# A change to a kernel

A Trainium2 kernel in raw Bass. Each change is traced through the code before it is run; then its result is given, and at the end why.

## The inputs

From the reference program:

~~~python
kernel_name = 'mk_xattn_ffn_d1_seqx_r2_9a55a3'
~~~

The reference program's inputs, by name, type and shape:

~~~text
x: float32 [2, 2048, 512]
ctx_1024: float32 [2, 77, 512]
L0_xattn_Wq: float32 [512, 512]
L0_xattn_bq: float32 [512]
L0_xattn_Wk: float32 [512, 512]
L0_xattn_bk: float32 [512]
L0_xattn_Wv: float32 [512, 512]
L0_xattn_bv: float32 [512]
L0_xattn_Wo: float32 [512, 512]
L0_xattn_bo: float32 [512]
L0_ffn_Wg: float32 [512, 2048]
L0_ffn_bg: float32 [2048]
L0_ffn_Wu: float32 [512, 2048]
L0_ffn_bu: float32 [2048]
L0_ffn_Wd: float32 [2048, 512]
L0_ffn_bd: float32 [512]
L0_ffn_Wq: float32 [512, 512]
L0_ffn_keys: float32 [4, 64, 2, 64]
L0_ffn_down_embed: float32 [2048, 512]
L0_ffn_up_embed: float32 [2048, 512]
~~~

## The kernel

This version passes the check below.

~~~python
from contextlib import ExitStack
import concourse.bass as bass
from concourse import mybir
B, T, D = 2, 2048, 512
S, NH, E = 77, 16, 32
F = 2048
NEXP, H, NK, TOP = 2048, 4, 64, 8
P = 128
EPS = 1e-5
KD = D // P
FB = F // P
EB = NEXP // P
ST = 512
TT = ST // P
NST = B * T // ST
HG = P // E
SW = HG * S
NS = NH * S
NC = -(-NS // P)
VW = 3 * E
NX = NEXP // NK
RING = 3
FIRST_RETRIEVAL = 7
LEAD = 9
ROWS = 3 * D
SLOT = 2 * ROWS
EH = 8
FAR = -3.0e38
def first_head(c):
    return (P * c) // S
def last_head(c):
    return min(NH - 1, (P * c + P - 1) // S)
class Engine:
    def __init__(self, engine, sem):
        self.engine, self.sem, self.count, self.seen = engine, sem, 0, {}
    def wait(self, *tokens):
        for t in tokens:
            if t is None:
                continue
            sem, value = t
            if self.seen.get(id(sem), 0) < value:
                self.seen[id(sem)] = value
                self.engine.wait_ge(sem, value)
    def do(self, make, *tokens):
        self.wait(*tokens)
        self.count += 1
        make(self.engine).then_inc(self.sem, 1)
        return (self.sem, self.count)
    def quiet(self, make, *tokens):
        self.wait(*tokens)
        make(self.engine)
    def last(self):
        return (self.sem, self.count) if self.count else None
class Dma:
    def __init__(self, sem):
        self.sem, self.count = sem, 0
    def start(self, eng, out, in_, *tokens):
        eng.wait(*tokens)
        self.count += 16
        eng.engine.dma_start(out, in_).then_inc(self.sem, 16)
        return (self.sem, self.count)
def program(nc, x, ctx_in, aWq, abq, aWk, abk, aWv, abv, aWo, abo,
            Wg, bg, Wu, bu, Wd, bd, rWq, rkeys, down, up, out):
    f32, f32r, bf16 = mybir.dt.float32, mybir.dt.float32r, mybir.dt.bfloat16
    ALU, ACT, AX = mybir.AluOpType, mybir.ActivationFunctionType, mybir.AxisListType
    stack = ExitStack()
    with stack:
        def sb(name, shape, dt=f32):
            return stack.enter_context(nc.sbuf_tensor(name, shape, dt))
        def sem(name):
            return stack.enter_context(nc.semaphore(name))
        PE, DVE = Engine(nc.tensor, sem("s_tensor")), Engine(nc.vector, sem("s_vector"))
        ACTE, POOL = Engine(nc.scalar, sem("s_scalar")), Engine(nc.gpsimd, sem("s_pool"))
        SP = Engine(nc.sync, None)
        def dma(name):
            return Dma(sem(name))
        bank = [stack.enter_context(nc.psum_tensor(f"bank{i}", [P, 512], f32)) for i in range(8)]
        bank_free = [[] for _ in range(8)]
        def f(ap):
            return ap.bitcast(f32)
        def take_bank(*banks):
            for b in banks:
                PE.wait(*bank_free[b])
                bank_free[b] = []
        def mm(o, l, r, first, final, loose=False):
            PE.quiet(lambda e: e.matmul(o, l, r, start=first, stop=final, skip_group_check=loose))
        def mm_end(o, l, r, first, final, *tokens, loose=False):
            return PE.do(lambda e: e.matmul(o, l, r, start=first, stop=final, skip_group_check=loose), *tokens)
        def three(o, lH, lL, rH, rL, first, final, loose=False):
            mm(o, lH, rH, first, False, loose=loose)
            mm(o, lH, rL, False, False, loose=loose)
            return mm_end(o, lL, rH, False, final, loose=loose)
        def flip(b, col, src, *tokens, rows=P, cols=P):
            return PE.do(lambda e: e.transpose(bank[b][0:cols, col:col + rows], src, ident[0:rows, 0:rows]),
                         *tokens)
        def part(src, high, low, *tokens, col=None):
            if col is None:
                th = ACTE.do(lambda e: e.activation(high, src, ACT.Copy), *tokens)
                tl = DVE.do(lambda e: e.tensor_tensor(low, src, f(high), ALU.subtract), th)
            else:
                th = ACTE.do(lambda e: e.activation(high, src, ACT.Identity, bias=col), *tokens)
                tl = DVE.do(lambda e: e.scalar_tensor_tensor(low, src, col, f(high), ALU.add, ALU.subtract), th)
            return th, tl
        kv_dram = nc.dram_tensor("kv_scratch", (B, P, 2 * NS + 2 * NC * VW), f32).ap()
        wq_dram = nc.dram_tensor("wq_scratch", (KD, P, 2, KD, P), f32).ap()
        wo_dram = nc.dram_tensor("wo_scratch", (P, 2 * KD * D), f32).ap()
        w2_dram = nc.dram_tensor("w2_scratch", (P, 2 * KD * D), f32).ap()
        mlp_dram = nc.dram_tensor("mlp_scratch", (FB, P, SLOT), f32).ap()
        exp_dram = nc.dram_tensor("expert_scratch", (EB, P, 4 * D), f32).ap()
        x1_dram = nc.dram_tensor("x1_scratch", (2, P, TT, D), f32).ap()
        ident = sb("ident", [P, P])
        bias_col = sb("bias_col", [P, 2 * KD + 2 * FB])
        bo_row, bd_row = sb("bo_row", [P, D]), sb("bd_row", [P, D])
        iota = sb("iota", [P, NK])
        rank_code = sb("rank_code", [P, TOP])
        t_id0 = POOL.do(lambda e: e.memset(ident[:, :], 0.0))
        t_id = POOL.do(lambda e: e.affine_select(out=ident[:, :], in_=ident[:, :], compare_op=ALU.not_equal,
                                                 fill=1.0, base=0, pattern=[[-1, P]], channel_multiplier=1), t_id0)
        POOL.do(lambda e: e.iota(iota[:, :], pattern=[[1, NK]], base=0, channel_multiplier=0,
                                 allow_small_or_imprecise_dtypes=True))
        POOL.do(lambda e: e.iota(rank_code[:, :], pattern=[[1, TOP]], base=-TOP, channel_multiplier=0,
                                 allow_small_or_imprecise_dtypes=True))
        early = ExitStack()
        def tmp(name, shape, dt=f32):
            return early.enter_context(nc.sbuf_tensor(name, shape, dt))
        d_const, d_kv, d_image = dma("s_const"), dma("s_kv"), dma("s_image")
        d_pieces, d_ctx, d_keys = dma("s_pieces"), dma("s_ctx"), dma("s_keys")
        mats = {"k": aWk, "v": aWv, "q": aWq, "o": aWo, "2": rWq}
        wraw = {n: tmp(f"raw_{n}", [P, KD, D]) for n in mats}
        d_mat = {n: dma(f"s_raw_{n}") for n in mats}
        braw = tmp("braw", [P, P])
        bv_row = tmp("bv_row", [P, D])
        craw = tmp("craw", [P, B, D])
        t_c = d_ctx.start(SP, craw[0:S, :, :], ctx_in.rearrange("b s d -> s b d"))
        t_mat = {"k": d_mat["k"].start(SP, wraw["k"][:, :, :], aWk.rearrange("(k p) n -> p k n", p=P))}
        nb = 2 * KD + 2 * FB
        at = 0
        for src, n in ((abq, KD), (abk, KD), (bg, FB), (bu, FB)):
            d_const.start(SP, braw[at:at + n, :], src.rearrange("(n p) -> n p", p=P))
            at += n
        for dst, src in ((bo_row, abo), (bd_row, bd), (bv_row, abv)):
            t_b = d_const.start(SP, dst[:, :], src.unsqueeze(0).to_broadcast([P, D]))
        for n in ("v", "q", "o", "2"):
            t_mat[n] = d_mat[n].start(SP, wraw[n][:, :, :], mats[n].rearrange("(k p) n -> p k n", p=P))
        kblk = tmp("kblk", [P, KD * P])
        keyT = tmp("keyT", [P, KD * P])
        rqT = tmp("rqT", [P, 2, KD * P])
        wkvT = tmp("wkvT", [P, 2, KD, D])
        cT = tmp("cT", [P, B, KD * S])
        vrow = tmp("vrow", [P, B, D])
        kbd = tmp("kbd", [P, NS])
        vexp = tmp("vexp", [P, NC * VW])
        kbdH, kbdL = tmp("kbdH", [P, NS], f32r), tmp("kbdL", [P, NS], f32r)
        vexH, vexL = tmp("vexH", [P, NC * VW], f32r), tmp("vexL", [P, NC * VW], f32r)
        imgH, imgL = tmp("imgH", [P, KD, D], f32r), tmp("imgL", [P, KD, D], f32r)
        t_kz = DVE.do(lambda e: e.memset(kblk[:, :], 0.0))
        t_f = flip(7, 0, braw[0:nb, :], t_b, t_id, rows=nb, cols=P)
        t_bias = DVE.do(lambda e: e.tensor_copy(bias_col[:, :], bank[7][:, 0:nb]), t_f)
        bank_free[7] = [t_bias]
        bq_c = [bias_col[:, k:k + 1] for k in range(KD)]
        bk_c = [bias_col[:, KD + k:KD + k + 1] for k in range(KD)]
        bg_c = [bias_col[:, 2 * KD + k:2 * KD + k + 1] for k in range(FB)]
        bu_c = [bias_col[:, 2 * KD + FB + k:2 * KD + FB + k + 1] for k in range(FB)]
        for q in range(KD):
            for r in range(2):
                p_, h = (2 * q + r) // H, (2 * q + r) % H
                t_kp = d_keys.start(SP, kblk[r * NK:(r + 1) * NK, q * P + r * NK:q * P + (r + 1) * NK],
                                    rkeys[h, :, p_, :], t_kz)
        for w, n in enumerate(("k", "v")):
            for k in range(KD):
                take_bank(k)
                for r in range(KD):
                    t_f = flip(k, r * P, wraw[n][:, r, k * P:(k + 1) * P], t_mat[n])
                if k % 2:
                    t_w = ACTE.do(lambda e: e.activation(wkvT[:, w, k, :], bank[k][:, :], ACT.Copy), t_f)
                else:
                    t_w = t_w0 = DVE.do(lambda e: e.tensor_copy(wkvT[:, w, k, :], bank[k][:, :]), t_f)
                bank_free[k] = [t_w]
            t_wT = [t_w, t_w0]
        for b_ in range(B):
            take_bank(4)
            for k in range(KD):
                t_f = flip(4, k * S, craw[0:S, b_, k * P:(k + 1) * P], t_c, rows=S, cols=P)
            t_cT = DVE.do(lambda e: e.tensor_copy(cT[:, b_, :], bank[4][:, 0:KD * S]), t_f)
            bank_free[4] = [t_cT]
            c3 = cT[:, b_, :].rearrange("p (k n) -> p k n", k=KD)
            take_bank(5)
            PE.wait(*t_wT)
            for k in range(KD):
                t_v = mm_end(bank[5][0:S, :], c3[:, k, :], wkvT[:, 1, k, :], k == 0, k == KD - 1, t_cT)
            t_v = DVE.do(lambda e: e.tensor_tensor(vrow[0:S, b_, :], bank[5][0:S, :], bv_row[0:S, :], ALU.add), t_v, t_b)
            bank_free[5] = [t_v]
            t_z = DVE.do(lambda e: e.memset(vexp[:, :], 0.0), ACTE.last())
            for h in range(NH):
                r = h * S
                while r < (h + 1) * S:
                    c = r // P
                    n = min((h + 1) * S, (c + 1) * P) - r
                    col = c * VW + (h - first_head(c)) * E
                    t_p = d_pieces.start(SP, vexp[r - c * P:r - c * P + n, col:col + E],
                                         vrow[r - h * S:r - h * S + n, b_, h * E:(h + 1) * E], t_v, t_z)
                    r += n
            t_k0 = DVE.do(lambda e: e.memset(kbd[:, :], 0.0), ACTE.last())
            for g in range(KD):
                b = 6 + g % 2
                take_bank(b)
                for k in range(KD):
                    t_k = mm_end(bank[b][:, 0:S], wkvT[:, 0, k, g * P:(g + 1) * P], c3[:, k, :], k == 0, k == KD - 1)
                for r in range(HG):
                    rows = slice(r * E, (r + 1) * E)
                    col = g * SW + r * S
                    t_kb = DVE.do(lambda e: e.tensor_scalar(
                        kbd[rows, col:col + S], bank[b][rows, 0:S], bk_c[g][rows, :], None, ALU.add), t_k, t_k0)
                bank_free[b] = [t_kb]
            t_saved = (d_kv.sem, d_kv.count) if b_ else None
            DVE.wait(t_saved)
            th, tl = part(kbd[:, :], kbdH[:, :], kbdL[:, :], t_kb, t_saved)
            o = 0
            for src in (kbdH, kbdL):
                d_kv.start(SP, kv_dram[b_, :, o:o + NS], f(src[:, :]), th, tl)
                o += NS
            th, tl = part(vexp[:, :], vexH[:, :], vexL[:, :], t_p)
            for src in (vexH, vexL):
                t_kv_saved = d_kv.start(SP, kv_dram[b_, :, o:o + NC * VW], f(src[:, :]), th, tl)
                o += NC * VW
        take_bank(4)
        for q in range(KD):
            t_f = flip(4, q * P, kblk[:, q * P:(q + 1) * P], t_kp)
        t_keyT = DVE.do(lambda e: e.tensor_copy(keyT[:, :], bank[4][:, :]), t_f)
        bank_free[4] = [t_keyT]
        t_image = None
        for n in ("q", "o", "2"):
            DVE.wait(t_image)
            ACTE.wait(t_image)
            for k in range(KD):
                b = k
                take_bank(b)
                if n != "2":
                    for r in range(KD):
                        t_f = flip(b, r * P, wraw[n][:, r, k * P:(k + 1) * P], t_mat[n])
                else:
                    bb = 4 + k % 2
                    take_bank(bb)
                    for q in range(KD):
                        t_f = flip(bb, q * P, wraw[n][:, k, q * P:(q + 1) * P], t_mat[n])
                    t_r = DVE.do(lambda e: e.tensor_copy(rqT[:, k % 2, :], bank[bb][:, :]), t_f)
                    bank_free[bb] = [t_r]
                    for q in range(KD):
                        c = slice(q * P, (q + 1) * P)
                        t_f = mm_end(bank[b][:, c], rqT[:, k % 2, c], keyT[:, c], True, True, t_r, t_keyT)
                th, tl = part(bank[b][:, :], imgH[:, k, :], imgL[:, k, :], t_f)
                bank_free[b] = [th, tl]
            for i, src in enumerate((imgH, imgL)):
                if n == "q":
                    for g in range(KD):
                        t_image = d_image.start(SP, wq_dram[g, :, i, :, :], f(src[:, :, g * P:(g + 1) * P]), th, tl)
                else:
                    dst = wo_dram if n == "o" else w2_dram
                    t_image = d_image.start(SP, dst[:, i * KD * D:(i + 1) * KD * D],
                                            f(src[:, :, :]).rearrange("p k n -> p (k n)"), th, tl)
        everyone = [PE.last(), DVE.last(), ACTE.last(), POOL.last(), t_image, t_kv_saved]
        for e in (PE, DVE, ACTE, POOL, SP):
            e.wait(*everyone)
        early.close()
        ring = [sb(f"ring{i}", [P, SLOT], f32r) for i in range(RING)]
        raw = [sb(f"raw{i}", [P, D]) for i in range(2)]
        keysH, keysL = sb("keysH", [P, NS], f32r), sb("keysL", [P, NS], f32r)
        valsH, valsL = sb("valsH", [P, NC * VW], f32r), sb("valsL", [P, NC * VW], f32r)
        xt = sb("xt", [P, TT, D])
        zTs = [(sb(f"zT{i}H", [P, KD, ST], f32r), sb(f"zT{i}L", [P, KD, ST], f32r)) for i in range(2)]
        wide = sb("wide", [P, 2 * KD * ST], f32r)
        qH = wide[:, 0:KD * ST].rearrange("p (k t) -> p k t", k=KD)
        qL = wide[:, KD * ST:2 * KD * ST].rearrange("p (k t) -> p k t", k=KD)
        narrow = sb("narrow", [P, 2 * EH * P], f32r)
        eH = narrow[:, 0:EH * P].rearrange("p (c t) -> p c t", c=EH)
        eL = narrow[:, EH * P:2 * EH * P].rearrange("p (c t) -> p c t", c=EH)
        plain = sb("plain", [P, NC * P + D])
        probs = plain[:, 0:NC * P]
        att = plain[:, NC * P:NC * P + D]
        sims3 = sb("sims3", [P, D])
        sims = [plain[:, t * D:(t + 1) * D] for t in range(TT - 1)] + [sims3[:, :]]
        zn = sb("zn", [P, D])
        result = [sb(f"result{i}", [P, D]) for i in range(2)] + raw
        gate = [sb(f"gate{i}", [P, ST]) for i in range(2)]
        hidH = [sb(f"hid{i}H", [P, ST], f32r) for i in range(2)]
        hidL = [sb(f"hid{i}L", [P, ST], f32r) for i in range(2)]
        dense = [sb(f"dense{i}", [P, TT * P]) for i in range(2)]
        kept = [sb(f"kept{i}", [P, TT * P], bf16) for i in range(H)]
        spreadV, spreadG = sb("spreadV", [P, TT * P]), sb("spreadG", [P, TT * P])
        firsts = [sb(f"firsts{i}", [P, TT, H * NX]) for i in range(2)]
        seconds = [sb(f"seconds{i}", [P, TT, H * NK]) for i in range(2)]
        counts = [sb(f"counts{i}", [P, TT, H * NX], bf16) for i in range(2)]
        codes = [sb(f"codes{i}", [P, TT, H * NK], bf16) for i in range(2)]
        clamps = sb("clamps", [P, 2, TT])
        stats = sb("stats", [P, 2, 6])
        mv = sb("mv", [P, TT, 2])
        std, rstd = sb("std", [P, TT]), sb("rstd", [P, TT])
        mx, den, rden = (sb(n, [P, NH]) for n in ("mx", "den", "rden"))
        HT, HC = H * TOP, H * TOP * TOP
        top = sb("top", [P, 2 * HT])
        index = sb("index", [P, 2 * HT], mybir.dt.uint32)
        index_f = sb("index_f", [P, 2 * HT])
        cand = sb("cand", [P, HC])
        left = sb("left", [P, HC])
        weight = sb("weight", [P, HC])
        best, count, row, beyond = (sb(n, [P, HT]) for n in ("best", "count", "row", "beyond"))
        total, inv = sb("total", [P, H]), sb("inv", [P, H])
        onehot = sb("onehot", [P, H * TOP * NK], bf16)
        NB = FB + EB
        MLP, EXPERT = 0, 1
        pairs = [(kind, j) for j in range(FB) for kind in (MLP, EXPERT)]
        lead = [(MLP, j) for j in range(LEAD)]
        for j in range(EB):
            lead += [(EXPERT, j)] + ([(MLP, j + LEAD)] if j + LEAD < FB else [])
        order = lead + pairs * (NST - 1)
        d_ring = [dma(f"s_ring{i}") for i in range(RING)]
        d_save = [dma(f"s_save{i}") for i in range(RING)]
        d_raw = [dma(f"s_raw{i}") for i in range(2)]
        slot_ready, slot_free, t_written, made = {}, [None] * RING, {}, {}
        raw_free, raw_sent, raw_used = [[], []], [], [0]
        raw_order = []
        for kind, m in lead:
            cols = slice(m * P, (m + 1) * P)
            if kind == MLP:
                for W in (Wg, Wu):
                    raw_order.append((lambda r: r[:, :].rearrange("p (k n) -> p k n", k=KD),
                                      W[:, cols].rearrange("(k p) n -> p k n", p=P)))
            for W in (Wd,) if kind == MLP else (down, up):
                raw_order.append((lambda r: r[:, :], W[cols, :]))
        def send_raw():
            n = len(raw_sent)
            if n < len(raw_order):
                dst, src = raw_order[n]
                raw_sent.append(d_raw[n % 2].start(SP, dst(raw[n % 2]), src, *raw_free[n % 2]))
        def make_slot(n):
            s = n % RING
            mlp, j = order[n][0] == MLP, order[n][1]
            words = 3 * D if mlp else 2 * D
            tokens = []
            for c in range(3 if mlp else 2):
                r = raw_used[0]
                raw_used[0] += 1
                hi = ring[s][:, c * D:(c + 1) * D]
                lo = ring[s][:, words + c * D:words + (c + 1) * D]
                free = [slot_free[s], made.get(n - RING)]
                DVE.wait(*free)
                if not mlp and c == 0:
                    b = 6 + j % 2
                    take_bank(b)
                    for k in range(KD):
                        t_f = flip(b, k * P, raw[r % 2][:, k * P:(k + 1) * P], raw_sent[r])
                    th, tl = part(bank[b][:, :], hi, lo, t_f, *free)
                    bank_free[b] = [th, tl]
                    raw_free[r % 2] = [t_f]
                else:
                    th, tl = part(raw[r % 2][:, :], hi, lo, raw_sent[r], *free)
                    raw_free[r % 2] = [th, tl]
                tokens += [th, tl]
                send_raw()
            slot_ready[n] = tokens
            dst = mlp_dram[j] if mlp else exp_dram[j]
            t_written[order[n]] = made[n] = d_save[s].start(SP, dst, f(ring[s][:, 0:2 * words]), *tokens)
        def fill_slot(n):
            if n >= NB * NST:
                return
            if n < NB:
                make_slot(n)
                return
            s = n % RING
            mlp, j = order[n][0] == MLP, order[n][1]
            src = mlp_dram[j] if mlp else exp_dram[j]
            slot_ready[n] = [d_ring[s].start(SP, f(ring[s][:, 0:(6 if mlp else 4) * D]), src,
                                             slot_free[s], t_written[order[n]], made.get(n - RING))]
        x_v = x.rearrange("b (s t p) d -> (b s) p t d", t=TT, p=P)
        out_v = out.rearrange("b (s t p) d -> (b s) p t d", t=TT, p=P)
        d_x, d_x1 = dma("s_x"), dma("s_x1")
        d_wq = [dma(f"s_wq{i}") for i in range(2)]
        d_wide = dma("s_wide")
        d_res = [dma(f"s_res{i}") for i in range(TT)]
        d_out = [dma(f"s_out{i}") for i in range(TT)]
        x_sent, x1_saved, retrieved, spread_done = {}, {}, {}, {}
        stats_used, zn_used = [[], []], [None, None]
        def statistics(t, *tokens):
            ts = DVE.do(lambda e: e.bn_stats(stats[:, t % 2, :], xt[:, t, :]), *tokens, *stats_used[t % 2])
            tm = DVE.do(lambda e: e.bn_aggr(mv[:, t, :], stats[:, t % 2, :]), ts, zn_used[0])
            stats_used[t % 2] = [tm]
            return tm
        def normalise(zT, tm, t_z, row, t_row):
            te = DVE.do(lambda e: e.tensor_scalar(std[:, :], mv[:, :, 1], EPS, None, ALU.add), tm, zn_used[0])
            tq = ACTE.do(lambda e: e.activation(std[:, :], std[:, :], ACT.Sqrt), te)
            yield
            t_std = DVE.do(lambda e: e.reciprocal(rstd[:, :], std[:, :]), tq)
            def centre(t):
                tz = zn_used[0] = DVE.do(lambda e: e.tensor_scalar(
                    zn[:, :], xt[:, t, :], mv[:, t, 0:1], rstd[:, t:t + 1], ALU.subtract, ALU.mult), t_std, zn_used[1])
                t_row.append(POOL.do(lambda e: e.tensor_tensor(xt[:, t, :], xt[:, t, :], row[:, :], ALU.add), tz))
                return tz
            tz = centre(0)
            yield
            for t in range(TT):
                b = 6 + t % 2
                take_bank(b)
                for k in range(KD):
                    zn_used[1] = flip(b, k * P, zn[:, k * P:(k + 1) * P], tz)
                tok = slice(t * P, (t + 1) * P)
                src = bank[b][:, :].rearrange("p (k t) -> p k t", k=KD)
                th, tl = part(src, zT[0][:, :, tok], zT[1][:, :, tok], zn_used[1])
                bank_free[b] = [th, tl]
                t_z.append([th, tl])
                if t + 1 < TT:
                    tz = centre(t + 1)
                yield
        def send_x(i):
            x_sent[i] = d_x.start(SP, xt[:, :, :], x_v[i], x1_saved.get(i - 1), zn_used[0])
        def attention(i):
            zT = zTs[i % 2]
            t_x = x_sent.pop(i)
            if i % (NST // B) == 0:
                o = 0
                for dst, n in ((keysH, NS), (keysL, NS), (valsH, NC * VW), (valsL, NC * VW)):
                    d_kv.start(SP, f(dst[:, :]), kv_dram[i // (NST // B), :, o:o + n], PE.last())
                    o += n
            t_kv = (d_kv.sem, d_kv.count)
            def send_wq(g):
                c = (g % 2) * 2 * KD * P
                return d_wq[g % 2].start(SP, f(narrow[:, c:c + 2 * KD * P]),
                                         wq_dram[g].rearrange("p a k n -> p (a k n)"), PE.last())
            t_wq = {g: send_wq(g) for g in range(2)}
            yield
            for t in range(TT):
                tm = statistics(t, t_x)
                yield
            t_bo, t_z = [], []
            for _ in normalise(zT, tm, t_z, bo_row, t_bo):
                yield
            t_z = t_z[-1]
            for g in range(KD):
                b = 6 + g % 2
                take_bank(b)
                PE.wait(*t_z, t_wq[g])
                c = (g % 2) * 2 * KD * P
                for k in range(KD):
                    w = narrow[:, c + k * P:c + (k + 1) * P]
                    w_ = narrow[:, c + (KD + k) * P:c + (KD + k + 1) * P]
                    t_q = three(bank[b][:, :], w, w_, zT[0][:, k, :], zT[1][:, k, :], k == 0, k == KD - 1)
                th, tl = part(bank[b][:, :], qH[:, g, :], qL[:, g, :], t_q, col=bq_c[g])
                bank_free[b] = [th, tl]
                t_qs = [th, tl]
                if g + 2 < KD:
                    t_wq[g + 2] = send_wq(g + 2)
                yield
            t_pad = DVE.do(lambda e: e.memset(probs[:, NS:NC * P], 0.0))
            def scores(t, half):
                tok = slice(t * P, (t + 1) * P)
                for g in (2 * half, 2 * half + 1):
                    b = 6 + g % 2
                    take_bank(b)
                    PE.wait(*t_qs, t_kv)
                    c = slice(g * SW, (g + 1) * SW)
                    t_s = three(bank[b][:, 0:SW], qH[:, g, tok], qL[:, g, tok], keysH[:, c], keysL[:, c], True, True)
                    v = bank[b][:, 0:SW].rearrange("p (h s) -> p h s", h=HG)
                    hs = slice(g * HG, (g + 1) * HG)
                    pv = probs[:, c].rearrange("p (h s) -> p h s", h=HG)
                    t_m = DVE.do(lambda e: e.tensor_reduce(mx[:, hs], v, AX.X, ALU.max), t_s)
                    t_d = DVE.do(lambda e: e.tensor_tensor(
                        pv, v, mx[:, hs].unsqueeze(2).to_broadcast([P, HG, S]), ALU.subtract), t_m)
                    bank_free[b] = [t_d]
                if not half:
                    return None
                t_e = ACTE.do(lambda e: e.activation(probs[:, 0:NS], probs[:, 0:NS], ACT.Exp, scale=E ** -0.5), t_d)
                t_n = DVE.do(lambda e: e.tensor_reduce(den[:, :], probs[:, 0:NS].rearrange("p (h s) -> p h s", h=NH),
                                                       AX.X, ALU.add), t_e)
                t_r = DVE.do(lambda e: e.reciprocal(rden[:, :], den[:, :]), t_n)
                return t_e, t_r
            def turn_probs(c0, c1, t_e, banks):
                for b, lo in zip(banks, range(c0, c1, 4)):
                    hi = min(lo + 4, c1)
                    take_bank(b)
                    for c in range(lo, hi):
                        t_f = flip(b, (c - lo) * P, probs[:, c * P:(c + 1) * P], t_e, t_pad)
                    ap = lambda z: z[:, lo - c0:hi - c0, :].rearrange("p c t -> p (c t)")
                    th, tl = part(bank[b][:, 0:(hi - lo) * P], ap(eH), ap(eL), t_f)
                    bank_free[b] = [th, tl]
                return [th, tl]
            def products(c0, c1, b, t_parts):
                PE.wait(*t_parts)
                for c in range(c0, c1):
                    h0, h1 = first_head(c), last_head(c)
                    w = (h1 - h0 + 1) * E
                    t_o = three(bank[b][:, h0 * E:h0 * E + w], eH[:, c - c0, :], eL[:, c - c0, :],
                                valsH[:, c * VW:c * VW + w], valsL[:, c * VW:c * VW + w],
                                c == 0, c == NC - 1, loose=True)
                return t_o
            t_o3 = []
            for t in range(TT):
                tok = slice(t * P, (t + 1) * P)
                scores(t, 0)
                yield
                t_e, t_r = scores(t, 1)
                if t == TT - 1:
                    t_w = d_wide.start(SP, f(wide[:, :]), wo_dram, PE.last())
                yield
                yield
                parts_ = turn_probs(0, EH, t_e, (6, 7))
                yield
                take_bank(6)
                products(0, EH, 6, parts_)
                parts_ = turn_probs(EH, NC, t_e, (7,))
                yield
                t_o = products(EH, NC, 6, parts_)
                t_a = DVE.do(lambda e: e.tensor_tensor(
                    att.rearrange("p (h e) -> p h e", h=NH), bank[6][:, :].rearrange("p (h e) -> p h e", h=NH),
                    rden[:, :].unsqueeze(2).to_broadcast([P, NH, E]), ALU.mult), t_o, t_r)
                bank_free[6] = [t_a]
                yield
                take_bank(7)
                for k in range(KD):
                    t_f = flip(7, k * P, att[:, k * P:(k + 1) * P], t_a)
                th, tl = part(bank[7][:, :].rearrange("p (k t) -> p k t", k=KD), zT[0][:, :, tok], zT[1][:, :, tok], t_f)
                bank_free[7] = [th, tl]
                t_o3.append([th, tl])
                yield
            for t in range(TT):
                tok = slice(t * P, (t + 1) * P)
                b = 6 + t % 2
                take_bank(b)
                PE.wait(*t_o3[t], t_w)
                for k in range(KD):
                    t_y = three(bank[b][:, :], zT[0][:, k, tok], zT[1][:, k, tok], wide[:, k * D:(k + 1) * D],
                                wide[:, (KD + k) * D:(KD + k + 1) * D], k == 0, k == KD - 1)
                t_x1 = DVE.do(lambda e: e.tensor_tensor(xt[:, t, :], bank[b][:, :], xt[:, t, :], ALU.add), t_y, t_bo[t])
                bank_free[b] = [t_x1]
                tm = statistics(t, t_x1)
                yield
            t_w = d_wide.start(SP, f(wide[:, :]), w2_dram, PE.last())
            t_z2, t_bd = [], []
            for _ in normalise(zT, tm, t_z2, bd_row, t_bd):
                yield
            t_sim = []
            for t in range(TT):
                tok = slice(t * P, (t + 1) * P)
                b = 6 + t % 2
                take_bank(b)
                PE.wait(*t_z2[t], t_w)
                for k in range(KD):
                    t_y = three(bank[b][:, :], zT[0][:, k, tok], zT[1][:, k, tok], wide[:, k * D:(k + 1) * D],
                                wide[:, (KD + k) * D:(KD + k + 1) * D], k == 0, k == KD - 1)
                t_c = ACTE.do(lambda e: e.activation(sims[t], bank[b][:, :], ACT.Copy), t_y)
                bank_free[b] = [t_c]
                t_sim.append(t_c)
                yield
            x1_saved[i] = d_x1.start(SP, x1_dram[i % 2], xt[:, :, :], *t_bd)
            attended[i] = (t_sim, t_z2)
        attended = {}
        def retrieval(i, t):
            V = DVE.do
            i_ = i % 2
            first, second = firsts[i_][:, t, :], seconds[i_][:, t, :]
            code, row_n = codes[i_][:, t, :], counts[i_][:, t, :]
            t_sim = attended[i][0][t]
            sim = sims[t].rearrange("p (g n) -> p g n", g=2 * H)
            top3 = top[:, :].rearrange("p (g n) -> p g n", g=2 * H)
            for g in range(2 * H):
                t1 = V(lambda e: e.max(top3[:, g, :], sim[:, g, :]), t_sim)
                t1 = V(lambda e: e.max_index(index[:, g * TOP:(g + 1) * TOP], top3[:, g, :], sim[:, g, :]), t1)
                if g % 4 == 3:
                    yield
            t1 = V(lambda e: e.tensor_copy(index_f[:, :], index[:, :]), t1)
            t5 = V(lambda e: e.tensor_tensor(
                first.rearrange("p (h n) -> p h n", h=H), sim[:, 0:H, 0:NX],
                top3[:, 0:H, 0:1].to_broadcast([P, H, NX]), ALU.subtract), t1, *spread_done.get(i - 2, []))
            t5 = V(lambda e: e.tensor_tensor(
                second.rearrange("p (h n) -> p h n", h=H), sim[:, H:2 * H, :],
                top3[:, H:2 * H, 0:1].to_broadcast([P, H, NK]), ALU.subtract), t5)
            c4 = cand[:, :].rearrange("p (h a b) -> p h a b", h=H, a=TOP)
            for h in range(H):
                t2 = V(lambda e: e.tensor_tensor(
                    c4[:, h, :, :], top3[:, h, :].unsqueeze(2).to_broadcast([P, TOP, TOP]),
                    top3[:, H + h, :].unsqueeze(1).to_broadcast([P, TOP, TOP]), ALU.add), t1)
            c2 = cand[:, :].rearrange("p (h n) -> p h n", h=H)
            l2 = left[:, :].rearrange("p (h n) -> p h n", h=H)
            b2 = best[:, :].rearrange("p (h n) -> p h n", h=H)
            for h in range(H):
                t3 = V(lambda e: e.max(b2[:, h, :], c2[:, h, :]), t2)
                t3 = V(lambda e: e.match_replace(l2[:, h, :], b2[:, h, :], c2[:, h, :], FAR), t3)
                if h == 1:
                    yield
            t4 = V(lambda e: e.tensor_tensor(weight[:, :].rearrange("p (h n) -> p h n", h=H), c2,
                                             b2[:, :, 0:1].to_broadcast([P, H, TOP * TOP]), ALU.subtract), t3)
            t4 = ACTE.do(lambda e: e.activation(weight[:, :], weight[:, :], ACT.Exp), t4)
            ta = ACTE.do(lambda e: e.activation(first, first, ACT.Exp), t5)
            tb = ACTE.do(lambda e: e.activation(second, second, ACT.Exp), t5)
            yield
            t3 = V(lambda e: e.tensor_tensor(left[:, :], left[:, :], cand[:, :], ALU.is_lt), t3)
            t_n = V(lambda e: e.tensor_reduce(count[:, :], left[:, :].rearrange("p (r n) -> p r n", n=TOP), AX.X, ALU.add), t3)
            oh = onehot[:, 0:H * TOP * NX].rearrange("p (h r i) -> p h r i", h=H, r=TOP)
            for h in range(H):
                t9 = V(lambda e: e.tensor_tensor(
                    oh[:, h], iota[:, 0:NX].unsqueeze(1).to_broadcast([P, TOP, NX]),
                    index_f[:, h * TOP:(h + 1) * TOP].unsqueeze(2).to_broadcast([P, TOP, NX]), ALU.is_equal), t1)
            yield
            of = onehot[:, 0:H * TOP * NX].rearrange("p (m i) -> p m i", i=NX)
            t9 = V(lambda e: e.tensor_tensor(of, of, count[:, :].unsqueeze(2).to_broadcast([P, HT, NX]), ALU.mult), t9, t_n)
            t9 = fold(oh, NX, row_n, t9)
            yield
            t4 = V(lambda e: e.tensor_tensor(weight[:, :], weight[:, :], left[:, :], ALU.mult), t4, t3)
            t4 = V(lambda e: e.tensor_reduce(row[:, :], weight[:, :].rearrange("p (r n) -> p r n", n=TOP), AX.X, ALU.add), t4)
            t6 = V(lambda e: e.tensor_reduce(total[:, :], row[:, :].rearrange("p (h n) -> p h n", h=H), AX.X, ALU.add), t4)
            t6 = V(lambda e: e.reciprocal(inv[:, :], total[:, :]), t6)
            t8 = V(lambda e: e.tensor_tensor(first.rearrange("p (h n) -> p h n", h=H), first.rearrange("p (h n) -> p h n", h=H),
                                             inv[:, :].unsqueeze(2).to_broadcast([P, H, NX]), ALU.mult), ta, t6)
            t7 = V(lambda e: e.scalar_tensor_tensor(beyond[:, :], index_f[:, 0:HT], float(NX), row[:, :],
                                                    ALU.is_ge, ALU.mult), t6)
            b3 = beyond[:, :].rearrange("p (h n) -> p h n", h=H)
            t7 = V(lambda e: e.tensor_tensor(b3, b3, inv[:, :].unsqueeze(2).to_broadcast([P, H, TOP]), ALU.mult), t7)
            t7 = V(lambda e: e.tensor_reduce(clamps[:, i_, t:t + 1], beyond[:, :], AX.X, ALU.add), t7)
            yield
            oh = onehot[:, :].rearrange("p (h r i) -> p h r i", h=H, r=TOP)
            for h in range(H):
                tc = V(lambda e: e.tensor_tensor(
                    oh[:, h], iota[:, :].unsqueeze(1).to_broadcast([P, TOP, NK]),
                    index_f[:, HT + h * TOP:HT + (h + 1) * TOP].unsqueeze(2).to_broadcast([P, TOP, NK]), ALU.is_equal), t9)
                if h % 2:
                    yield
            for h in range(H):
                tc = V(lambda e: e.tensor_tensor(
                    oh[:, h], oh[:, h], rank_code[:, :].unsqueeze(2).to_broadcast([P, TOP, NK]), ALU.mult), tc)
                if h % 2:
                    yield
            tc = fold(oh, NK, code, tc)
            tc = V(lambda e: e.tensor_scalar(code, code, float(TOP), None, ALU.add), tc)
            retrieved[i] = retrieved.get(i, []) + [tc, t8, t7, tb]
            yield
        def fold(oh, n, dst, token):
            for m in (4, 2):
                token = DVE.do(lambda e: e.tensor_tensor(
                    oh[:, :, 0:m, :].rearrange("p h r i -> p h (r i)"), oh[:, :, 0:m, :].rearrange("p h r i -> p h (r i)"),
                    oh[:, :, m:2 * m, :].rearrange("p h r i -> p h (r i)"), ALU.add), token)
            return DVE.do(lambda e: e.tensor_tensor(dst.rearrange("p (h i) -> p h i", h=H),
                                                    oh[:, :, 0, :], oh[:, :, 1, :], ALU.add), token)
        dense_ready, dense_free = {}, [None, None]
        kept_free = [None] * H
        IB = P // NK
        def spread(i, eb):
            i_ = i % 2
            d4 = dense[eb % 2][:, :].rearrange("p (t i j) -> p t i j", t=TT, i=IB)
            def by_first(a, h):
                o = h * NX + eb * IB
                return a[i_][:, :, o:o + IB].unsqueeze(3).to_broadcast([P, TT, IB, NK])
            def by_second(a, h):
                return a[i_][:, :, h * NK:(h + 1) * NK].unsqueeze(2).to_broadcast([P, TT, IB, NK])
            def shaped(a):
                return a[:, :].rearrange("p (t i j) -> p t i j", t=TT, i=IB)
            kp = POOL.last()
            for h in range(H):
                k4 = shaped(kept[h])
                k = DVE.do(lambda e: e.tensor_tensor(k4, by_second(codes, h), by_first(counts, h), ALU.is_lt),
                           *retrieved[i], kept_free[h])
                yield
                if h == 0:
                    v4 = shaped(spreadV)
                    k = DVE.do(lambda e: e.tensor_tensor(v4, k4, by_first(firsts, h), ALU.mult), k)
                    kept_free[h] = k
                    yield
                    k = k0 = DVE.do(lambda e: e.tensor_tensor(d4, v4, by_second(seconds, h), ALU.mult), k, dense_free[eb % 2])
                    if eb == EB - 1:
                        last = d4[:, :, IB - 1, NK - 1]
                        k0 = DVE.do(lambda e: e.tensor_tensor(last, last, clamps[:, i_, :], ALU.add), k)
                    yield
                else:
                    g4 = shaped(spreadG)
                    kp = POOL.do(lambda e: e.tensor_tensor(g4, k4, by_first(firsts, h), ALU.mult), k, kp)
                    kept_free[h] = kp
                    kp = POOL.do(lambda e: e.tensor_tensor(g4, g4, by_second(seconds, h), ALU.mult), kp)
                    kp = POOL.do(lambda e: e.tensor_tensor(d4, d4, g4, ALU.add), kp, k0)
            dense_ready[i, eb] = kp
            if eb == EB - 1:
                spread_done[i] = [kp, DVE.last()]
        def all_weights():
            for i in range(NST):
                for eb in range(EB):
                    while experts_done[0] < i * EB + eb - 1 or len(retrieved.get(i, [])) < 4 * TT:
                        yield
                    for _ in spread(i, eb):
                        yield
        def background():
            for t in range(TT):
                yield from retrieval(0, t)
            for i in range(1, NST):
                yield from attention(i)
                for t in range(TT):
                    yield from retrieval(i, t)
                    if t == 0 and i + 1 < NST:
                        send_x(i + 1)
                while current[0] < i:
                    yield
        for _ in range(2):
            send_raw()
        send_x(0)
        for n in range(RING):
            fill_slot(n)
        for _ in attention(0):
            pass
        send_x(1)
        def project(i, n, m, wH, wL, ready):
            nb_ = n % NB
            if nb_ == 0:
                take_bank(*range(TT))
            PE.wait(*ready)
            for t in range(TT):
                tok = slice(t * P, (t + 1) * P)
                k = three(bank[t][:, :], hidH[m][:, tok], hidL[m][:, tok], wH, wL, nb_ == 0, nb_ == NB - 1)
            slot_free[n % RING] = k
            fill_slot(n + RING)
            if nb_ == NB - 1:
                finish(i, k)
        def send_back(i):
            for t in range(TT):
                t_back[t] = d_res[t].start(SP, result[t][:, :], x1_dram[i % 2, :, t, :], x1_saved[i],
                                           (d_out[t].sem, d_out[t].count), *(raw_free[t - 2] if t >= 2 else ()))
        def finish(i, k):
            for t in range(TT):
                r = result[t]
                t_r = DVE.do(lambda e: e.tensor_tensor(r[:, :], bank[t][:, :], r[:, :], ALU.add), k, t_back[t])
                bank_free[t] = [t_r]
                d_out[t].start(SP, out_v[i][:, t, :], r[:, :], t_r)
        t_back = [None] * TT
        experts_done, current = [0], [0]
        weights, beside = all_weights(), background()
        def aside(n, quarter):
            next(weights, None)
            for _ in range(2 if n < FIRST_RETRIEVAL or (n < NB and quarter == 0) else 1):
                next(beside, None)
        later = None
        for n in range(NST * NB):
            i, nb_ = n // NB, n % NB
            kind, j = order[n]
            m = n % 2
            zT = zTs[i % 2]
            w = ring[n % RING]
            if nb_ == 0:
                current[0] = i
                while i not in attended:
                    next(beside)
                PE.wait(*(tok for z in attended[i][1] for tok in z))
            if nb_ == NB - 1:
                send_back(i)
            take_bank(4)
            PE.wait(*slot_ready.pop(n))
            words = (3 if kind == MLP else 2) * D
            for k in range(KD):
                c = k * P
                t_g0 = three(bank[4][:, :], w[:, c:c + P], w[:, words + c:words + c + P],
                             zT[0][:, k, :], zT[1][:, k, :], k == 0, k == KD - 1)
            if kind == MLP:
                t_s = ACTE.do(lambda e: e.activation(gate[m][:, :], bank[4][:, :], ACT.Silu, bias=bg_c[j]), t_g0)
                aside(n, 0)
                take_bank(5)
                for k in range(KD):
                    c = D + k * P
                    t_g = three(bank[5][:, :], w[:, c:c + P], w[:, words + c:words + c + P],
                                zT[0][:, k, :], zT[1][:, k, :], k == 0, k == KD - 1)
                t_h = DVE.do(lambda e: e.scalar_tensor_tensor(gate[m][:, :], bank[5][:, :], bu_c[j], gate[m][:, :],
                                                              ALU.add, ALU.mult), t_g, t_s)
            else:
                t_s = ACTE.do(lambda e: e.activation(gate[m][:, :], bank[4][:, :], ACT.Silu), t_g0)
                aside(n, 0)
                while (i, j) not in dense_ready:
                    next(weights)
                take_bank(5)
                for t in range(TT):
                    t_g = flip(5, t * P, dense[j % 2][:, t * P:(t + 1) * P], dense_ready[i, j])
                dense_free[j % 2] = t_g
                experts_done[0] += 1
                t_h = DVE.do(lambda e: e.tensor_tensor(gate[m][:, :], bank[5][:, :], gate[m][:, :], ALU.mult), t_g, t_s)
            bank_free[4], bank_free[5] = [t_s], [t_h]
            ready = part(gate[m][:, :], hidH[m][:, :], hidL[m][:, :], t_h)
            aside(n, 1)
            if later:
                project(*later)
            aside(n, 2)
            o = words - D
            later = (i, n, m, w[:, o:o + D], w[:, words + o:words + o + D], ready)
            aside(n, 3)
        project(*later)
        for d in (*d_out, *d_save, d_kv, d_image, d_x1):
            SP.wait((d.sem, d.count))
_INS = ["x", "ctx_1024", "L0_xattn_Wq", "L0_xattn_bq", "L0_xattn_Wk", "L0_xattn_bk", "L0_xattn_Wv", "L0_xattn_bv",
        "L0_xattn_Wo", "L0_xattn_bo", "L0_ffn_Wg", "L0_ffn_bg", "L0_ffn_Wu", "L0_ffn_bu", "L0_ffn_Wd", "L0_ffn_bd",
        "L0_ffn_Wq", "L0_ffn_keys", "L0_ffn_down_embed", "L0_ffn_up_embed"]
def kernel(**inputs):
    import numpy as np
    import concourse.bacc as bacc
    from concourse.bass_utils import run_bass_kernel_spmd
    nc = bacc.Bacc("TRN2", target_bir_lowering=False, num_devices=1)
    arrays, args = {}, []
    for name in _INS:
        a = np.ascontiguousarray(inputs[name])
        arrays[f"in_{name}"] = a
        args.append(nc.dram_tensor(f"in_{name}", a.shape, mybir.dt.from_np(a.dtype), kind="ExternalInput").ap())
    args.append(nc.dram_tensor("out_0", (B, T, D), mybir.dt.float32, kind="ExternalOutput").ap())
    program(nc, *args)
    r = run_bass_kernel_spmd(nc, [arrays], core_ids=[0])
    return r.results[0]["out_0"]
~~~

## The check

Each version is built for the chip and then run in the instruction-level simulator with its race detector on. The run must end, and the outputs must be finite and agree with the reference within bounds. A version can fail by a data race, a semaphore race, a deadlock, NaN or inf, wrong values, a read of memory that it has not written, or a refusal by the build. The simulator fills memory that was never written with NaN and refuses most reads of bytes that still belong to an earlier tile.

## Change 1, to the kernel above

~~~diff
--- before.py
+++ after.py
@@ -20,7 +20,7 @@
 VW = 3 * E
 NX = NEXP // NK
 RING = 3
-FIRST_RETRIEVAL = 7
+ATT_PACE, RET_PACE = 0.66, 1.35
 LEAD = 9
 ROWS = 3 * D
 SLOT = 2 * ROWS
@@ -560,11 +560,13 @@
             t_sim = attended[i][0][t]
             sim = sims[t].rearrange("p (g n) -> p g n", g=2 * H)
             top3 = top[:, :].rearrange("p (g n) -> p g n", g=2 * H)
-            for g in range(2 * H):
-                t1 = V(lambda e: e.max(top3[:, g, :], sim[:, g, :]), t_sim)
-                t1 = V(lambda e: e.max_index(index[:, g * TOP:(g + 1) * TOP], top3[:, g, :], sim[:, g, :]), t1)
-                if g % 4 == 3:
-                    yield
+            for half in range(2):
+                gs = range(half * H, (half + 1) * H)
+                for g in gs:
+                    t1 = V(lambda e: e.max(top3[:, g, :], sim[:, g, :]), t_sim)
+                for g in gs:
+                    t1 = V(lambda e: e.max_index(index[:, g * TOP:(g + 1) * TOP], top3[:, g, :], sim[:, g, :]), t1)
+                yield
             t1 = V(lambda e: e.tensor_copy(index_f[:, :], index[:, :]), t1)
             t5 = V(lambda e: e.tensor_tensor(
                 first.rearrange("p (h n) -> p h n", h=H), sim[:, 0:H, 0:NX],
@@ -582,9 +584,9 @@
             b2 = best[:, :].rearrange("p (h n) -> p h n", h=H)
             for h in range(H):
                 t3 = V(lambda e: e.max(b2[:, h, :], c2[:, h, :]), t2)
+            yield
+            for h in range(H):
                 t3 = V(lambda e: e.match_replace(l2[:, h, :], b2[:, h, :], c2[:, h, :], FAR), t3)
-                if h == 1:
-                    yield
             t4 = V(lambda e: e.tensor_tensor(weight[:, :].rearrange("p (h n) -> p h n", h=H), c2,
                                              b2[:, :, 0:1].to_broadcast([P, H, TOP * TOP]), ALU.subtract), t3)
             t4 = ACTE.do(lambda e: e.activation(weight[:, :], weight[:, :], ACT.Exp), t4)
@@ -685,15 +687,18 @@
                         yield
         def background():
             for t in range(TT):
-                yield from retrieval(0, t)
+                for _ in retrieval(0, t):
+                    yield 0.5
             for i in range(1, NST):
-                yield from attention(i)
+                for _ in attention(i):
+                    yield ATT_PACE
                 for t in range(TT):
-                    yield from retrieval(i, t)
+                    for _ in retrieval(i, t):
+                        yield 1.0 if i == 1 else RET_PACE
                     if t == 0 and i + 1 < NST:
                         send_x(i + 1)
                 while current[0] < i:
-                    yield
+                    yield 1.0
         for _ in range(2):
             send_raw()
         send_x(0)
@@ -725,12 +730,13 @@
                 bank_free[t] = [t_r]
                 d_out[t].start(SP, out_v[i][:, t, :], r[:, :], t_r)
         t_back = [None] * TT
-        experts_done, current = [0], [0]
+        experts_done, current, spent = [0], [0], [0.0]
         weights, beside = all_weights(), background()
-        def aside(n, quarter):
+        def aside():
             next(weights, None)
-            for _ in range(2 if n < FIRST_RETRIEVAL or (n < NB and quarter == 0) else 1):
-                next(beside, None)
+            spent[0] -= 1.0
+            while spent[0] < 0.0:
+                spent[0] += next(beside, 1.0)
         later = None
         for n in range(NST * NB):
             i, nb_ = n // NB, n % NB
@@ -754,7 +760,7 @@
                              zT[0][:, k, :], zT[1][:, k, :], k == 0, k == KD - 1)
             if kind == MLP:
                 t_s = ACTE.do(lambda e: e.activation(gate[m][:, :], bank[4][:, :], ACT.Silu, bias=bg_c[j]), t_g0)
-                aside(n, 0)
+                aside()
                 take_bank(5)
                 for k in range(KD):
                     c = D + k * P
@@ -764,7 +770,7 @@
                                                               ALU.add, ALU.mult), t_g, t_s)
             else:
                 t_s = ACTE.do(lambda e: e.activation(gate[m][:, :], bank[4][:, :], ACT.Silu), t_g0)
-                aside(n, 0)
+                aside()
                 while (i, j) not in dense_ready:
                     next(weights)
                 take_bank(5)
@@ -775,13 +781,13 @@
                 t_h = DVE.do(lambda e: e.tensor_tensor(gate[m][:, :], bank[5][:, :], gate[m][:, :], ALU.mult), t_g, t_s)
             bank_free[4], bank_free[5] = [t_s], [t_h]
             ready = part(gate[m][:, :], hidH[m][:, :], hidL[m][:, :], t_h)
-            aside(n, 1)
+            aside()
             if later:
                 project(*later)
-            aside(n, 2)
+            aside()
             o = words - D
             later = (i, n, m, w[:, o:o + D], w[:, words + o:words + o + D], ready)
-            aside(n, 3)
+            aside()
         project(*later)
         for d in (*d_out, *d_save, d_kv, d_image, d_x1):
             SP.wait((d.sem, d.count))
~~~

### Trace

1. The diff, hunk by hunk.
 - `FIRST_RETRIEVAL` is replaced by `ATT_PACE, RET_PACE = 0.66, 1.35`.
 - In `retrieval`, four `max` then four `max_index` per half, touching `top` and `index`, with one yield per half.
 - In `retrieval`, four `max` into `best`, a yield, then four `match_replace` into `left`.
 - `background` yields costs: 0.5 for retrieval of 0, 0.66 for attention, 1.0 or 1.35 for retrieval, 1.0 for idling.
 - `aside()` takes no arguments, subtracts 1.0 from `spent[0]` and resumes `beside` until it is non-negative.
 - The four call sites lose their arguments. No allocation, shape or semaphore is new. What moves is the place of each background piece among the main loop's instructions, and with it the use of banks 6 and 7.

2. Does the grouped `max`/`max_index` lose a dependence? After four `max`, `t1` is the token of the last. `max_index` for the first g waits for it, and the Vector count reaching that value covers the three earlier ones. The later `max_index` each wait for the preceding one. `tensor_copy(index_f...)` waits for the final token. The second half writes other columns of `top` and `index`. Each `max_index` still gets its own eight values as an operand. Closed.

3. Does the split `best`/`left` loop lose one? The first `match_replace` waits for `t3` of the fourth `max`, so all of `best` is ready. `weight` then waits for the last `match_replace`. Spread work may fall at the moved yield, but it writes only `kept`, `spreadV`, `spreadG` and `dense`. Closed.

4. Yields. One `retrieval` yields 2+1+1+1+1+1+2+2+1 = 12 times, as before, so four make 48. `attention` yields 1, then 4 statistics (2 to 5), 6 from `normalise` (6 to 11), 4 from the q loop (12 to 15), 7 for each of four t (16 to 43), 4, 6 and 4: 57 in all.

5. Can `while (i, j) not in dense_ready: next(weights)` spin for ever? It needs `retrieved[i]` to hold 16 tokens. For i = 0 the retrievals cost 48 × 0.5 = 24 asides, six iterations, and the first expert is at n = 9. For i = 1: 24 + 57 × 0.66 + 48 = about 109.6 of 128 asides. For i ≥ 2: 37.6 + 64.8 = about 102.4 of 128. All are ready in time, so this loop ends.

6. Do the double-buffered stores keep their order? Retrieval of i still starts only after `current[0]` has reached i − 1, by which time `spread_done[i - 2]` was set by the last expert of i − 2. `x1_dram[i % 2]` is rewritten about 38 asides into the next group, long after `finish` has waited for `t_back`. These hold.

7. Banks 6 and 7 are shared by `attention` and by `make_slot`, which runs from `project` during the first 32 iterations. Which banks does `attention` hold across a yield? The lines are `take_bank(6)`, `products(0, EH, 6, parts_)`, `parts_ = turn_probs(EH, NC, t_e, (7,))`, `yield`, `t_o = products(EH, NC, 6, parts_)`. Bank 6 holds a half-finished sum there, and `bank_free[6]` is `[]`. This is the fifth yield of each t: yields 20, 27, 34 and 41. The other yields leave a released bank.

8. When does `make_slot` take bank 6? For an expert with even j: `b = 6 + j % 2`. In `lead`, experts 0 to 6 sit at n = 9 + 2j and experts 7 to 15 at 16 + j. At iteration n, `project(*later)` runs for n − 1 and calls `fill_slot(n + 2)`, between the second and third asides. Even experts are therefore filled at iterations 7, 11, 15, 19, 22, 24, 26 and 28, just after aside number 4n + 1: 29, 45, 61, 77, 89, 97, 105, 113.

9. Where is attention(1) at those points? Asides 0 to 23 use exactly the 48 half-cost yields. Attention(1) begins at aside 24, and after aside a the yield reached is the smallest Y with 0.66 Y ≥ a − 23.
 - Aside 29: 6/0.66 = 9.09, so Y = 10, not held.
 - Aside 45: 22/0.66 = 33.33, so Y = 34 (33 gives 21.78, 34 gives 22.44). Yield 34 is the held one of t = 2.
 - Aside 61: 38/0.66 = 57.6, beyond the attention.
 The passing pace checks out: eight attention yields by the end of n = 6, then five per iteration, gives 11, 31 and 51 at iterations 7, 11 and 15; none is 20, 27, 34 or 41.

10. Following iteration n = 11. `project` for n = 10 calls `fill_slot(13)`, and order[13] is expert 2, so b = 6. `take_bank(6)` finds an empty list and waits for nothing. Four `flip` calls write all 512 columns of bank 6 over the partial sum of the first eight chunks. `part(bank[b][:, :], hi, lo, ...)` then has ScalarE and VectorE read bank 6, and `bank_free[6] = [th, tl]`.

11. At aside 46, 23/0.66 = 34.85 gives Y = 35, so attention resumes with `products(EH, NC, 6, parts_)`. It calls no `take_bank`; `PE.wait(*t_parts)` names the tokens of the earlier bank 7 split. `next(weights, None)` in between adds no TensorE wait. Chunks 8 and 9 have first heads 13 and 14, so the matmuls write columns 416 to 511 of bank 6. Nothing orders those writes after the ScalarE copy and the VectorE subtraction. The Trainium skill's PSUM page says that a TensorE write and a ScalarE or VectorE read of one bank and quadrant must be guarded by a semaphore. The two accesses are unordered, on the same bytes.

12. The attention output of t = 2 in supertile 1 is also damaged, since its partial sum was replaced by transposed expert weights. That wrong value would show only at the comparison, after the unordered accesses.

13. Weighing: the reordered Vector loops are sound and the loop budgets suffice. The new pace parks attention(1) with bank 6 half-accumulated exactly where expert 2's slot is built. This is fixed by the emission order, not by run-time luck. The forecast is a data race on PSUM bank 6, with wrong values behind it.

Verdict before the run: it fails with a data race (chance of passing: 4 in 100).

### Result

The version failed with a data race.

~~~text
PsumBankConflict: PSUM bank conflict (core 0): Activation READ(bank6) and the earlier PE WRITE(bank6) both use PSUM bank 6, partitions 0-31, and nothing orders them: the earlier instruction is PE instruction #1193 and engine Activation is only synchronized with PE instructions through #1187.
Prior Instruction I-3233 :  PE Matmult out=[dt.float32@bank6_set+448:[[512, 128], [1, 64]]] in=[dt.float32r@valsH_set+864:[[960, 128], [1, 64]], dt.float32r@narrow_set+1152:[[2048, 128], [1, 128]]] start_tensor_calc=False stop_tensor_calc=True tile_size=(128, 128) tile_position=(0, 0)  update:S[s_tensor]++1
Current Instruction I-3211 : ACT Activation wait:S[s_save1]>=64 out=[dt.float32r@ring1_set:[[3072, 128], [1, 512]]] in=[dt.float32@bank6_set:[[512, 128], [1, 512]], 0, 1, 0] func=ActivationFunctionType.Copy  update:S[s_scalar]++1
~~~

## Trying a fix

Steps 10 and 11 found it: I-3211 is the ScalarE half of expert 2's split into ring1, and I-3233, at column 448, is chunk 9 of `products`. A repair must stop attention from pausing with bank 6 open; dropping that `yield` does so at any pace.

~~~diff
--- before.py
+++ after.py
@@ -507,5 +507,4 @@
                 products(0, EH, 6, parts_)
                 parts_ = turn_probs(EH, NC, t_e, (7,))
-                yield
                 t_o = products(EH, NC, 6, parts_)
                 t_a = DVE.do(lambda e: e.tensor_tensor(
~~~

Both `products` calls and the read into `att` now fall in one piece, so every remaining yield leaves banks 6 and 7 with release tokens and `make_slot` can land anywhere. Attention drops from 57 yields to 53, about 35 asides, so retrieval ends earlier and the loop budgets keep their slack. Tokens still name only earlier instructions. The remaining risk is another pace-dependent ordering that the first error hid; none appears in the code. Chance of passing: 91 in 100.

The patched version passed the check.

By the code, no stop with bank 6 half summed remains, and the run bears this out by passing: the patch cures the fault and adds no wait. It gives up one resume point per token tile, four per supertile, so chunks 8 and 9 always follow at once. The try said that a repair must stop that pause, which is too strict: `b = 7` in `make_slot` should serve too (not run), since bank 7 is released at every yield. One pass does not prove each reordered Vector loop alone, and the patched version was not run on a chip.

## Why change 1 failed

`take_bank` empties a bank's free list, so a later taker is ordered only if the first user has left its release tokens there. A yield between the two calls of `products` breaks that rule: `make_slot` takes bank 6 in the gap, and the second call then writes the bank without waiting for the release tokens that `make_slot` left. Before the change only the pace protected these lines: yields 11, 31 and 51 at those fills all leave bank 6 released.

A chip would be harmed. The Trainium skill's PSUM page makes such a bank and quadrant overlap an error. The TensorE order alone also mixes expert weights into the attention sum (not run).

The trace in hindsight. The forecast was right. Steps 7 to 11 decided it, and they hold: the held yields 20, 27, 34 and 41, the fill after aside 45, and the missing `take_bank` on resumption. The recount agrees with 57 attention yields and 48 retrieval yields. One count in step 1 is off: the diff changes five `aside` call sites, not four (the first stands in both branches, so four run per iteration); nothing rests on it. PE #1193 minus #1187 is six, which fits the two `three` calls of chunks 8 and 9, likely counted from the last flip. The Vector read of step 11 is not in the message. The damaged sum of step 12 was not seen by itself, because the run stopped at the bank conflict; the patched version keeps expert transposes out of the open sum and passed the comparison.

To carry over. When a change re-paces interleaved generators, list each PSUM bank held across a yield with an empty free list, and check at every new resume point whether other emitted code takes that bank.
